# A change to a kernel

A Trainium2 kernel in raw Bass. Each change is traced through the code before it is run; then its result is given, and at the end why.

## The inputs

From the reference program:

~~~python
kernel_name = 'mk_perceiver_d2_seqx_r8_67aae6'
~~~

The reference program's inputs, by name, type and shape:

~~~text
x: float32 [1, 64, 128]
ctx_1024: float32 [1, 6272, 128]
mask_SxS2_ik0: int32 [64, 6272]
L0_xattn_W_q: float32 [128, 1024]
L0_xattn_W_k: float32 [128, 1024]
L0_xattn_W_v: float32 [128, 1024]
L0_xattn_W_o: float32 [1024, 128]
L0_attn_qkv: float32 [384, 128]
L0_attn_wo: float32 [128, 128]
L0_ffn_router_w: float32 [8, 128]
L0_ffn_gate_w: float32 [8, 512, 128]
L0_ffn_up_w: float32 [8, 512, 128]
L0_ffn_down_w: float32 [8, 128, 512]
L1_xattn_Wq: float32 [128, 1024]
L1_xattn_Wk: float32 [128, 1024]
L1_xattn_Wv: float32 [128, 1024]
L1_xattn_Wo: float32 [1024, 128]
L1_xattn_bo: float32 [128]
L1_attn_Wq: float32 [128, 128]
L1_attn_Wk: float32 [128, 128]
L1_attn_Wv: float32 [128, 128]
L1_attn_Wb: float32 [128, 4]
L1_attn_conv_w_q: float32 [128, 4]
L1_attn_conv_w_k: float32 [128, 4]
L1_attn_conv_w_v: float32 [128, 4]
L1_attn_fir_short_w: float32 [4, 32, 5]
L1_attn_fir_long_w: float32 [4, 32, 64]
L1_attn_mlp_w1: float32 [144, 128]
L1_attn_mlp_b1: float32 [128]
L1_attn_mlp_w2: float32 [128, 4]
L1_attn_mlp_b2: float32 [4]
L1_attn_logit_temp: float32 [1]
L1_attn_conv_res_logit: float32 [4]
L1_attn_rms_w: float32 [32]
L1_attn_Wo: float32 [128, 128]
L1_ffn_W_in: float32 [128, 512]
L1_ffn_b_in: float32 [512]
L1_ffn_W_out: float32 [512, 128]
L1_ffn_b_out: float32 [128]
~~~

## The kernel

This version passes the check below. Parts that the changes do not touch are left out, as marked.

~~~python
from contextlib import ExitStack
import numpy as np
import concourse.bass as bass
from concourse import mybir
P = 128
S = 64
D = 128
H = 16
DK = 64
PAIRS = H // 2
NK = 6272
KT = NK // P
CH = 7
TC = KT // CH
CK = TC * P
HALF = CK // 2
RT = H * S // P
EXPERTS = 8
FF = 512
FT = FF // P
AH, AD = 16, 8
DH, DD = 4, 32
FIR_S, FIR_L, TAPS = 5, 64, 4
SCALE_STEP = (CH - 1) * RT + 3
WARM = [0, 6, 6, 14, 6, 6]
FLOOR = 0.08
MASKED = -1e20
MASK_SLOTS = 5
NEVER = -1e30
LN_EPS = 1e-5
HALF_SCALE = 2.0 ** 15
CTX_SCALE = 2.0 ** 14
ROUND = 12582912.0
ALU = mybir.AluOpType
ACT = mybir.ActivationFunctionType
AX = mybir.AxisListType.X
F32 = mybir.dt.float32
BF16 = mybir.dt.bfloat16
F16 = mybir.dt.float16
I32 = mybir.dt.int32
U32 = mybir.dt.uint32
F32R = mybir.dt.float32r
CONST = {}
_at = 0
for _name, _width in [("ident", P), ("ones", P), ("block32", P), ("later", S), ("upto", S), ("head8", AH),
                      ("half", 2), ("cos", AD), ("sin", AD), ("head32", DH), ("iota8", EXPERTS),
                      ("power", 1)]:
    CONST[_name] = (_at, _at + _width)
    _at += _width
CONST_W = _at
PARAM = {}
# ... lines 52 to 57 left out
PARAM_W = _at
def constants():
    t = np.zeros((P, CONST_W), np.float32)
    def put(name, value):
        a, b = CONST[name]
        t[:, a:b] = value
# ... lines 64 to 70 left out
    put("head8", p // AD == np.arange(AH)[None])
    put("half", p // S == np.arange(2)[None])
    inv = (1.0 / 10000.0 ** (np.arange(0, AD, 2, dtype=np.float32) / AD)).astype(np.float32)
    ang = tok.astype(np.float32) * inv[None]
# ... lines 75 to 80 left out
def build(nc, dram):
    with ExitStack() as ctx:
        def sb(name, shape, dt=F32):
            return ctx.enter_context(nc.sbuf_tensor(name, shape, dt))
        sems = {}
        def sem(name):
            if name not in sems:
                sems[name] = ctx.enter_context(nc.semaphore(name))
            return sems[name]
        ps = ctx.enter_context(nc.psum_tensor("ps", [P, 8, 512], F32))
# ... lines 91 to 104 left out
        wq = sb("wq", [P, H * DK])
        wkT = sb("wkT", [P, PAIRS, D])
        wv = sb("wv", [P, H * DK])
        wo = sb("wo", [P, PAIRS, D])
# ... lines 109 to 117 left out
        wout = sb("wout", [P, FT, D])
        def C(name, rows=slice(0, P)):
            return cst[rows, CONST[name][0]:CONST[name][1]]
        def W(name, rows=slice(0, P)):
            return par[rows, PARAM[name][0]:PARAM[name][1]]
        ident = C("ident")
        regions = [[moe, EXPERTS * FF, 3 * EXPERTS * FF]]
        def late(rows, *shape):
            n = int(np.prod(shape))
            region = next(g for g in regions if g[2] - g[1] >= n)
            v = region[0][0:rows, region[1]:region[1] + n]
            region[1] += n
            return v.rearrange("p (a b) -> p a b", a=shape[0]) if len(shape) > 1 else v
        stats6 = sb("stats6", [P, 6])
        mv = sb("mv", [P, 2])
# ... lines 133 to 135 left out
        xnT = sb("xnT", [P, P])
        GT_hi = sb("GT_hi", [P, RT, P], F32R)
        GT_lo = sb("GT_lo", [P, RT, P], F32R)
        probs = sb("probs", [P, 2, CK])
# ... lines 140 to 147 left out
        U = sb("U", [P, RT, D])
        GT = U
        UT = sb("UT", [P, RT, P])
        OT = sb("OT", [P, PAIRS, 2, S])
        QT = OT[:, 0:4, :, :].rearrange("p j a s -> p (j a) s")
# ... lines 153 to 160 left out
        PT = probsT[:, 0, 0:4 * P].rearrange("p (j c) -> p j c", j=4)
# ... lines 162 to 173 left out
        meanw = sb("meanw", [P, EXPERTS])
        coef = sb("coef", [P, EXPERTS])
        share = sb("share", [P, 3, EXPERTS])
        sg = probs[:, :, 0:FT * S]
# ... lines 178 to 191 left out
        R = late(P, S)
        Z = ctxN[:, 0:S * S].rearrange("p (g c) -> p g c", g=8)
# ... lines 194 to 227 left out
        DMAS = {"x": 1, "cst": 1, "par": 1, "in0": 2, "out0": 2, "in1": 2, "out1": 2, "small_attn": 1, "experts": 3,
                "delta": 2, "ffn": 2}
        def loaded(eng, *names):
            for name in names:
                eng.wait_ge(sem("ld_" + name), 16 * DMAS[name])
        @block.sync
        def _(sp):
            def load(name, dst, src):
                sp.dma_start(dst, dram[src]).then_inc(sem("ld_" + name), 16)
            load("x", x[:], "x")
            load("cst", cst[:], "cst")
            for c in range(CH):
                keys, slot = slice(c * CK, (c + 1) * CK), c % MASK_SLOTS
                landed = sem(f"ld_chunk{c}")
                sp.dma_start(ctxT_raw[:, keys], dram["ctxT"][:, keys]).then_inc(landed, 16)
                if c >= MASK_SLOTS:
                    sp.wait_ge(sem("mask_ready"), c - MASK_SLOTS + 1)
                for a in range(2):
                    sp.dma_start(mask_raw[a * S:(a + 1) * S, slot * CK:(slot + 1) * CK],
                                 dram["mask"][:, keys]).then_inc(landed, 16)
                sp.dma_start(ctxN[:, keys], dram["ctxN"][:, keys]).then_inc(landed, 16)
                if c == 0:
                    load("par", par[:], "par")
            for name, t, src in (("out0", wv, "wv0"), ("out0", wo, "wo0"), ("ffn", win, "win"), ("ffn", wout, "wout"),
                                 ("small_attn", a_w, "a_w"), ("delta", d_w, "d_w"), ("delta", w1s, "w1s")):
                load(name, t[:], src)
            sp.wait_ge(sem("ctxT_ready"), CH)
            sp.wait_ge(sem("mask_ready"), CH)
            load("experts", gateT, "gateT")
            load("experts", upT, "upT")
            load("experts", downT, "downT")
            sp.wait_ge(sem("g_ready"), 1)
            load("in1", wq[:], "wq1")
            load("in1", wkT[:], "wkT1")
            sp.wait_ge(sem("y_ready"), 1)
            load("out1", wv[:], "wv1")
            load("out1", wo[:], "wo1")
            sp.wait_ge(sem("result"), 1)
            sp.dma_start(dram["out"], out_s).then_inc(sem("stored"), 16)
            sp.wait_ge(sem("stored"), 16)
        def flash_pe(pe, L):
            base = L * CH * RT
            scores_ready, exp_done = sem("scores_ready"), sem("exp_done")
            turned = [sem("turned_lo"), sem("turned_hi")]
            copied = [sem("copied_lo"), sem("copied_hi")]
            pv_done, u_added = sem("pv_done"), sem("u_added")
            def scores(c, r):
                n, b, first = c * RT + r, r % 2, isinstance(c, int) and c == 0
                if not (first and r < 2):
                    pe.wait_ge(exp_done if L else sem("masked"), base + n - 1)
                if r == 0 and L == 0:
                    pe.wait_ge(sem("ctxT_ready"), c + 1)
                for h in range(2):
                    out = ps[:, 2 * b + h, 0:HALF]
                    keys = bass.ds(c * CK + h * HALF, HALF)
                    pe.matmul(out, GT_hi[:, r, :], ctxT_hi[:, keys], start=True, stop=False)
                    pe.matmul(out, GT_hi[:, r, :], ctxT_lo[:, keys], start=False, stop=False)
                    ins = pe.matmul(out, GT_lo[:, r, :], ctxT_hi[:, keys], start=False, stop=True)
                ins.then_inc(scores_ready, 1)
            def turn(c, r):
                n, b, first = c * RT + r, r % 2, isinstance(c, int) and c == 0
                pe.wait_ge(exp_done, base + n + 1)
                for part, tiles in enumerate((range(0, 4), range(4, TC))):
                    if not (first and r == 0):
                        pe.wait_ge(copied[part], base + n)
                    for k in tiles:
                        ins = pe.transpose(ps[:, 4 + part, (k % 4) * P:(k % 4 + 1) * P],
                                           probs[:, b, k * P:(k + 1) * P], ident)
                    ins.then_inc(turned[part], 1)
            def pv(c, r):
                n, b, first = c * RT + r, r % 2, isinstance(c, int) and c == 0
                if L == 1:
                    pe.wait_ge(sem("uppers"), 2 * n + 2)
                    if first and r == 0:
                        pe.wait_ge(sem("ctx_parts"), CH)
                    if not (first and r < 2):
                        pe.wait_ge(u_added, base + n - 1)
                    parts = ctxN_parts[:, bass.ds(2 * c * CK, 2 * CK)]
                    for p_part, c_part in ((0, 0), (0, 1), (1, 0)):
# ... lines 307 to 309 left out
                        for k in range(TC):
                            ins = pe.matmul(ps[:, 6 + b, 0:D], probsT_parts[:, b, p_part, k * P:(k + 1) * P],
                                            parts[:, c_part * CK + k * D:c_part * CK + (k + 1) * D],
                                            start=(c_part == 0 and p_part == 0 and k == 0),
                                            stop=(p_part == 1 and k == TC - 1))
                    ins.then_inc(pv_done, 1)
                    return
                pe.wait_ge(copied[0], base + n + 1)
                pe.wait_ge(copied[1], base + n + 1)
                if not (first and r < 2):
                    pe.wait_ge(u_added, base + n - 1)
                if L == 0 and isinstance(n, int) and n == SCALE_STEP:
                    pe.wait_ge(sem("scale_diag"), 1)
                    pe.matmul(ps[:, 6 + b, D:2 * D], C("ones"), scale_diag, start=True, stop=True)
# ... lines 324 to 327 left out
            def chunk(c, last=False):
                for r in range(RT):
                    if r < RT - 2:
                        scores(c, r + 2)
                    elif not last:
                        scores(c + 1, r + 2 - RT)
                    pv(c, r)
                    if r < RT - 1:
                        turn(c, r + 1)
                    elif not last:
                        turn(c + 1, 0)
# ... lines 339 to 345 left out
        def flash_act(act, L):
# ... lines 347 to 349 left out
            def exps(c, r):
                n, b, first = c * RT + r, r % 2, isinstance(c, int) and c == 0
                act.wait_ge(nm_ready, base + n + 1)
                new = negmax[:, bass.ds(n + RT, 1)]
                act.activation(alpha[:, bass.ds(n, 1)], negmax[:, bass.ds(n, 1)], ACT.Exp, bias=new, scale=-1.0)
                pr = probs[:, b, :].rearrange("p (h k) -> p h k", h=2)
                if L and not (first and r < 2):
                    act.wait_ge(sem("turned_hi"), base + n - 1)
                act.activation(pr, ps[:, 2 * b:2 * b + 2, 0:HALF] if L else pr, ACT.Exp, bias=new, scale=DK ** -0.5,
                               accum_out=chunksum[:, bass.ds(n, 1)]).then_inc(exp_done, 1)
            def copy_lo(c, r):
                n, b, first = c * RT + r, r % 2, isinstance(c, int) and c == 0
                act.wait_ge(turned, base + n + 1)
                if not (first and r < 2):
                    act.wait_ge(pv_done, base + n - 1)
                if L == 1:
# ... lines 366 to 370 left out
                    return
                act.copy(probsT[:, b, 0:4 * P], ps[:, 4, :]).then_inc(copied, 1)
                if L == 0:
                    act.wait_ge(sem("turned_hi"), base + n + 1)
                    act.copy(probsT[:, b, 4 * P:CK], ps[:, 5, 0:(TC - 4) * P]).then_inc(sem("copied_hi"), 1)
            def chunk(c, last=False):
                for r in range(RT):
                    copy_lo(c, r)
                    if r < RT - 1:
                        exps(c, r + 1)
                    elif not last:
                        exps(c + 1, 0)
# ... lines 383 to 387 left out
        def flash_dve(dve, L):
# ... lines 389 to 392 left out
            def maximum(c, r):
                n, b, first = c * RT + r, r % 2, isinstance(c, int) and c == 0
                dve.wait_ge(scores_ready, base + n + 1)
                src = ps[:, 2 * b:2 * b + 2, 0:HALF]
                if L == 0:
                    if r == 0:
                        dve.wait_ge(sem("mask_ready"), c + 1)
                    if not (first and r < 2):
                        dve.wait_ge(sem("turned_hi"), base + n - 1)
                    masked = probs[:, b, :].rearrange("p (h k) -> p h k", h=2)
# ... lines 403 to 411 left out
            def add(c, r):
                n, b, first = c * RT + r, r % 2, isinstance(c, int) and c == 0
                dve.wait_ge(sem("exp_done"), base + n + 1)
                if not first:
                    dve.wait_ge(den_added, base + n - RT + 1)
                dve.scalar_tensor_tensor(den[:, r:r + 1], den[:, r:r + 1], alpha[:, bass.ds(n, 1)],
                                         chunksum[:, bass.ds(n, 1)], ALU.mult, ALU.add).then_inc(den_added, 1)
                dve.wait_ge(pv_done, base + n + 1)
                if L == 0 and isinstance(n, int) and n == SCALE_STEP:
                    dve.tensor_copy(scale_rows, ps[:, 6 + b, D:2 * D]).then_inc(sem("scale_rows"), 1)
                if not first:
                    dve.wait_ge(u_added, base + n - RT + 1)
                dve.scalar_tensor_tensor(U[:, r, :], U[:, r, :], alpha[:, bass.ds(n, 1)],
                                         ps[:, 6 + b, 0:D], ALU.mult, ALU.add).then_inc(u_added, 1)
            def scale(r):
                dve.wait_ge(den_added, base + (CH - 1) * RT + r + 1)
                dve.reciprocal(rden[:, r:r + 1], den[:, r:r + 1]).then_inc(sem("den_inverted"), 1)
                dve.wait_ge(u_added, base + (CH - 1) * RT + r + 1)
                dve.wait_ge(sem("den_inverted"), L * RT + r + 1)
                dve.tensor_scalar(U[:, r, :], U[:, r, :], rden[:, r:r + 1], None, ALU.mult).then_inc(
                    sem("u_scaled"), 1)
            def lowers(c, r):
                n, b = c * RT + r, r % 2
                for part, (a, w) in enumerate(((0, 4 * P), (4 * P, CK - 4 * P))):
                    dve.wait_ge(sem("uppers"), 2 * n + part + 1)
                    dve.scalar_tensor_tensor(probsT_parts[:, b, 1, a:a + w], ps[:, 4 + part, 0:w], HALF_SCALE,
                                             probsT_parts[:, b, 0, a:a + w], ALU.mult,
                                             ALU.subtract).then_inc(copied[part], 1)
            def chunk(c, first=False, last=False):
                for r in range(RT):
                    if r < RT - 1:
# ... lines 443 to 445 left out
                    if r > 0:
                        add(c, r - 1)
                    elif not first:
                        add(c - 1, RT - 1)
                    if L == 1:
                        lowers(c, r)
                    elif r == 1 and not last:
                        channel_max(c + 1)
                    elif r == 0 and last:
                        channel_scales()
                    if last and r > 0:
                        scale(r - 1)
            def channel_max(c):
                dve.wait_ge(sem("ctxT_ready"), c + 1)
                dve.tensor_reduce(ch_amax[:, bass.ds(c, 1)], ctxT_hi[:, bass.ds(c * CK, CK)].bitcast(F32), AX,
                                  ALU.max, apply_absolute_value=True).then_inc(sem("ch_max"), 1)
# ... lines 462 to 479 left out
            maximum(0, 0)
            chunk(0, first=True)
            with dve.Fori(1, CH - 1) as c:
                chunk(c)
# ... lines 484 to 486 left out
        def norm_dve(dve, seq, i):
            seq(dve.bn_stats(stats6[:], x[:]))
            seq(dve.bn_aggr(mv[:], stats6[:]))
            dve.tensor_scalar(veps[:], mv[:, 1:2], LN_EPS, None, ALU.add).then_inc(sem("ln_var"), 1)
            dve.wait_ge(sem("ln_rstd"), i + 1)
            dve.tensor_scalar(xn[:], x[:], mv[:, 0:1], rstd[:], ALU.subtract, ALU.mult).then_inc(sem("ln_xn"), 1)
            dve.wait_ge(sem("ln_turned"), i + 1)
            dve.tensor_copy(xnT[:], ps[:, 7, 0:P]).then_inc(sem("ln_xnT"), 1)
            dve.wait_ge(sem("ln_xnT"), i + 1)
        def norm_pool(pool, i):
            pool.wait_ge(sem("ln_var"), i + 1)
            pool.tensor_tensor(rstd[:], veps[:], C("power"), ALU.pow).then_inc(sem("ln_rstd"), 1)
        def stay_warm(pe, bank, k):
            for _ in range(k):
                pe.matmul(ps[:, bank, 0:P], ident, ident, start=True, stop=True)
        def norm_pe(pe, i):
            if i:
                stay_warm(pe, 2, WARM[i])
            pe.wait_ge(sem("ln_xn"), i + 1)
            pe.transpose(ps[:, 7, 0:P], xn[:], ident).then_inc(sem("ln_turned"), 1)
            stay_warm(pe, 2, 2)
        def fold_q_pe(pe, L, i, src):
            for j in range(PAIRS):
                ins = pe.matmul(ps[:, 0, j * S:(j + 1) * S], wq[:, j * P:(j + 1) * P], src[:, 0:S],
                                start=True, stop=True)
            ins.then_inc(sem("q_ready"), 1)
            pe.wait_ge(sem("q_copied"), i + 1)
            for j in range(PAIRS):
                for par_ in range(2):
                    rows = slice(par_ * DK, (par_ + 1) * DK)
                    ins = pe.matmul(ps[:, 1 + par_, j * S:(j + 1) * S], wkT[rows, j, :], QT[rows, j, :],
                                    start=True, stop=True)
            ins.then_inc(sem("g_ready"), 1)
        def fold_q_dve(dve, seq, i):
            dve.wait_ge(sem("q_ready"), i + 1)
            dve.tensor_copy(QT.rearrange("p j s -> p (j s)"), ps[:, 0, :]).then_inc(sem("q_copied"), 1)
            dve.wait_ge(sem("g_ready"), i + 1)
            if i == 2:
                dve.tensor_copy(GT[:, 0:4, :].rearrange("p r c -> p (r c)"), ps[:, 1, :]).then_inc(
                    sem("g_copied"), 1)
                return
            seq(dve.tensor_copy(GT_hi[:, 0:4, :].rearrange("p r c -> p (r c)"), ps[:, 1, :]))
            for half in range(2):
                if half == 1:
                    dve.wait_ge(sem("g_copied"), 3 * i + 2)
                hi = GT_hi[:, 4 * half:4 * half + 4, :].rearrange("p r c -> p (r c)").bitcast(F32)
                dve.tensor_tensor(GT_lo[:, 4 * half:4 * half + 4, :].rearrange("p r c -> p (r c)"),
                                  ps[:, 1 + half, :], hi, ALU.subtract).then_inc(sem("g_copied"), 1)
        def fold_q_act(act, i):
            act.wait_ge(sem("g_ready"), i + 1)
            act.copy((GT if i == 2 else GT_hi)[:, 4:8, :].rearrange("p r c -> p (r c)"), ps[:, 2, :]).then_inc(
                sem("g_copied"), 1)
        def project_pe(pe, L, i):
            pe.wait_ge(sem("ut_copied"), 2 * i + 2)
            for j in range(PAIRS):
                for par_ in range(2):
                    h, g = 2 * j + par_, par_ * PAIRS + j
                    ins = pe.matmul(ps[par_ * DK:(par_ + 1) * DK, 2, j * S:(j + 1) * S],
                                    wv[:, h * DK:(h + 1) * DK], UT[:, g // 2, (g % 2) * S:(g % 2 + 1) * S],
                                    start=True, stop=True)
            ins.then_inc(sem("o_ready"), 1)
            for j in range(PAIRS):
                if j % (PAIRS // 2) == 0:
                    pe.wait_ge(sem("o_copied"), 2 * i + 1 + j // (PAIRS // 2))
                ins = pe.matmul(ps[:, 3, 0:D], OT[:, j, :, :].rearrange("p a s -> p (a s)"), wo[:, j, :],
                                start=(j == 0), stop=(j == PAIRS - 1))
            ins.then_inc(sem("y_ready"), 1)
        def project_dve(dve, i):
            dve.wait_ge(sem("o_ready"), i + 1)
            for part in range(2):
                js = slice(part * PAIRS // 2, (part + 1) * PAIRS // 2)
                dve.tensor_copy(OT[:, js, :, :], ps[:, 2, :].rearrange("p (j s) -> p j s", j=PAIRS)[:, js, :]
                                .unsqueeze(2).broadcast_to([P, PAIRS // 2, 2, S])).then_inc(sem("o_copied"), 1)
            dve.wait_ge(sem("y_ready"), i + 1)
        def turn_u_pe(pe, L):
            for r in range(RT):
                pe.wait_ge(sem("u_scaled"), L * RT + r + 1)
                ins = pe.transpose(ps[:, r // 4, (r % 4) * P:(r % 4 + 1) * P], U[:, r, :], ident)
                if r % 4 == 3:
                    ins.then_inc(sem("u_turned"), 1)
        def turn_u_dve(dve, seq, L):
            dve.wait_ge(sem("u_turned"), 2 * L + 1)
            ut, src = UT[:, 0:4, :].rearrange("p r c -> p (r c)"), ps[:, 0, :]
            if L == 1:
                dve.tensor_scalar(ut, src, ch_back[:], None, ALU.mult).then_inc(sem("ut_copied"), 1)
            else:
                dve.tensor_copy(ut, src).then_inc(sem("ut_copied"), 1)
        def turn_u_act(act, L):
            act.wait_ge(sem("u_turned"), 2 * L + 2)
            ut, src = UT[:, 4:8, :].rearrange("p r c -> p (r c)"), ps[:, 1, :]
            if L == 1:
                act.activation(ut, src, ACT.Copy, scale=ch_back[:]).then_inc(sem("ut_copied"), 1)
            else:
                act.copy(ut, src).then_inc(sem("ut_copied"), 1)
        @block.tensor
        def _(pe):
            loaded(pe, "cst", "in0")
            norm_pe(pe, 0)
            pe.wait_ge(sem("ln_xnT"), 1)
            fold_q_pe(pe, 0, 0, xnT)
            stay_warm(pe, 6, 8)
            pe.wait_ge(sem("g_copied"), 3)
            flash_pe(pe, 0)
            turn_u_pe(pe, 0)
            loaded(pe, "out0")
            project_pe(pe, 0, 0)
            norm_pe(pe, 1)
            pe.wait_ge(sem("ln_xnT"), 2)
            loaded(pe, "small_attn")
            pe.matmul(ps[:, 0, 0:2 * D], xnT[:], a_w[:, 0:2 * D], start=True, stop=True)
            pe.matmul(ps[:, 1, 0:D], xnT[:], a_w[:, 2 * D:3 * D], start=True, stop=True).then_inc(sem("a_qkv"), 1)
            stay_warm(pe, 6, 6)
            pe.wait_ge(sem("a_rotated"), 1)
            pe.transpose(ps[:, 2, 0:P], qk[:, 0:D], ident)
            pe.transpose(ps[:, 2, P:2 * P], qk[:, D:2 * D], ident).then_inc(sem("a_turned"), 1)
            stay_warm(pe, 6, 6)
            pe.wait_ge(sem("a_kexp"), 1)
            for hh in range(2):
                ins = pe.matmul(ps[hh * S:(hh + 1) * S, 3, :], aqT[:, hh * S:(hh + 1) * S],
                                kexp[:, 8 * hh:8 * hh + 8, :], start=True, stop=True)
            ins.then_inc(sem("a_scores"), 1)
            stay_warm(pe, 6, 18)
            pe.wait_ge(sem("a_probs"), 1)
            for j in range(4):
                ins = pe.transpose(ps[:, 4, j * P:(j + 1) * P], sm[:, 2 * j:2 * j + 2, :].rearrange("p a t -> p (a t)"),
                                   ident)
            ins.then_inc(sem("a_pturned"), 1)
            pe.wait_ge(sem("a_pcopied"), 1)
            for hh in range(2):
                for j in range(4):
                    pr = 4 * hh + j
                    ins = pe.matmul(ps[0:S, 5, pr * 16:(pr + 1) * 16], PT[:, j, hh * S:(hh + 1) * S],
                                    vblk[:, pr, :, :].rearrange("p a d -> p (a d)"), start=True, stop=True)
            ins.then_inc(sem("a_out"), 1)
            pe.wait_ge(sem("a_ocopied"), 1)
            pe.transpose(ps[:, 6, 0:S], o_s[:], C("ident", slice(0, S))[:, 0:S]).then_inc(sem("a_oturned"), 1)
            pe.wait_ge(sem("a_oT"), 1)
            pe.matmul(ps[:, 5, 128:256], oT[:].rearrange("p a s -> p (a s)"), a_w[:, 3 * D:4 * D],
                      start=True, stop=True).then_inc(sem("a_y"), 1)
            norm_pe(pe, 2)
            pe.wait_ge(sem("ln_xnT"), 3)
            loaded(pe, "par", "experts")
            pe.matmul(ps[:, 0, 0:EXPERTS], xnT[:], W("router"), start=True, stop=True).then_inc(sem("m_logits"), 1)
            def gate_up(e):
                b = e % 2
                if e >= 2:
                    pe.wait_ge(sem("m_h"), e - 1)
                for w, bank in ((gateT, 2 + b), (upT, 4 + b)):
                    for f in range(FT):
                        ins = pe.matmul(ps[:, bank, f * S:(f + 1) * S], w[:, (e * FT + f) * P:(e * FT + f + 1) * P],
                                        xnT[:, 0:S], start=True, stop=True)
                    ins.then_inc(sem("m_gate" if bank < 4 else "m_up"), 1)
            def down(e):
                pe.wait_ge(sem("m_h"), e + 1)
                for f in range(FT):
                    ins = pe.matmul(ps[:, 6 + e // 4, (e % 4) * D:(e % 4 + 1) * D],
                                    hT[:, e % 2, f, :, :].rearrange("p a s -> p (a s)"), downT[:, e * FT + f, :],
                                    start=(f == 0), stop=(f == FT - 1))
                ins.then_inc(sem("m_down"), 1)
            gate_up(0)
            gate_up(1)
            pe.wait_ge(sem("m_chosen"), 1)
            pe.matmul(ps[:, 1, 0:2 * EXPERTS], C("ones", slice(0, S)), rt16[0:S, :], start=True,
                      stop=True).then_inc(sem("m_counts"), 1)
            for e in range(2, EXPERTS):
                down(e - 2)
                gate_up(e)
            down(EXPERTS - 2)
            down(EXPERTS - 1)
            norm_pe(pe, 3)
            pe.wait_ge(sem("ln_xnT"), 4)
            loaded(pe, "in1")
            fold_q_pe(pe, 1, 1, xnT)
            stay_warm(pe, 6, 8)
            pe.wait_ge(sem("g_copied"), 6)
            flash_pe(pe, 1)
            turn_u_pe(pe, 1)
            loaded(pe, "out1")
            project_pe(pe, 1, 1)
            pe.wait_ge(sem("o1_ready"), 1)
            pe.transpose(ps[:, 7, 0:P], o1, ident).then_inc(sem("o1_turned"), 1)
            pe.wait_ge(sem("o1T_ready"), 1)
            fold_q_pe(pe, 1, 2, o1T)
            pe.wait_ge(sem("g_copied"), 8)
            for r in range(RT):
                ins = pe.matmul(ps[:, 3, r * S:(r + 1) * S], GT[:, r, :], o1T[:, 0:S], start=True, stop=True)
            ins.then_inc(sem("b_scores"), 1)
            pe.wait_ge(sem("f_wq"), 2)
            for f in range(FT):
                ins = pe.transpose(ps[:, 5, f * P:(f + 1) * P], wqi[:, f, :], ident)
            ins.then_inc(sem("f_wturned"), 1)
            stay_warm(pe, 6, 10)
            pe.wait_ge(sem("b_probs"), 1)
            pe.wait_ge(sem("f_wcopied"), 1)
            for j in range(4):
                ins = pe.transpose(ps[:, 4, j * P:(j + 1) * P], sm[:, 2 * j:2 * j + 2, :].rearrange("p a t -> p (a t)"),
                                   ident)
            ins.then_inc(sem("b_pturned"), 1)
            pe.wait_ge(sem("b_pcopied"), 1)
            for jj in range(2):
                rows = slice(jj * S, (jj + 1) * S)
                pe.matmul(ps[:, jj, :], xn[rows, :], PT[rows, :, :].rearrange("p j c -> p (j c)"), start=True,
                          stop=True).then_inc(sem("b_u"), 1)
            project_pe(pe, 1, 2)
            norm_pe(pe, 4)
            pe.wait_ge(sem("ln_xnT"), 5)
            loaded(pe, "delta")
            for i in range(3):
                ins = pe.matmul(ps[:, 0, i * S:(i + 1) * S], d_w[:, i * D:(i + 1) * D], xnT[:, 0:S],
                                start=True, stop=True)
            ins.then_inc(sem("d_qkv"), 1)
            pe.matmul(ps[:, 1, 0:S], W("wb"), xnT[:, 0:S], start=True, stop=True).then_inc(sem("d_beta"), 1)
            pe.wait_ge(sem("d_sq"), 1)
            pe.matmul(ps[:, 2, 0:2 * S], C("block32"), sq, start=True, stop=True).then_inc(sem("d_norm"), 1)
            for g in range(8):
                pe.wait_ge(sem("d_z"), g + 1)
                w = S - 8 * g
                pe.matmul(ps[:, g, 0:8 * w], C("block32"), Z[:, g, 0:8 * w], start=True,
# ... lines 705 to 754 left out
        def _(pool):
            steps = [0]
            def pseq(ins):
                steps[0] += 1
                ins.then_inc(sem("pool_step"), 1)
                pool.wait_ge(sem("pool_step"), steps[0])
            pool.memset(den[:], 0.0).then_inc(sem("cleared"), 1)
            pool.memset(U[:], 0.0).then_inc(sem("cleared"), 1)
            pool.memset(negmax[:, 0:RT], 3e38).then_inc(sem("cleared"), 1)
            for i in range(3):
                pool.memset(qkv_pad[i][:, 0:TAPS - 1], 0.0).then_inc(sem("pads"), 1)
# ... lines 766 to 768 left out
            for c in range(CH):
# ... lines 770 to 773 left out
                pool.tensor_tensor(ctxT_lo[:, keys], ctxT_raw[:, keys], ctxT_hi[:, keys].bitcast(F32),
                                   ALU.subtract).then_inc(sem("ctxT_ready"), 1)
                pool.tensor_scalar(maskb[:, keys], mask_raw[:, slot * CK:(slot + 1) * CK], 0.0, MASKED,
                                   ALU.is_equal, ALU.mult).then_inc(sem("mask_ready"), 1)
# ... lines 778 to 781 left out
            def split_context(c):
                pool.wait_ge(sem("pv_done"), (c + 1) * RT)
                keys = slice(c * CK, (c + 1) * CK)
                pseq(pool.tensor_tensor(scaled.rearrange("p (k d) -> p k d", d=D),
                                        ctxN[:, keys].rearrange("p (k d) -> p k d", d=D),
                                        scale_rows.unsqueeze(1).broadcast_to([P, TC, D]), ALU.mult))
                upper, lower = (ctxN_parts[:, (2 * c + i) * CK:(2 * c + i + 1) * CK] for i in range(2))
                pseq(pool.tensor_copy(upper, scaled))
                pool.tensor_tensor(lower, scaled, upper, ALU.subtract).then_inc(sem("ctx_parts"), 1)
                pool.wait_ge(sem("ctx_parts"), c + 1)
            pool.wait_ge(sem("scale_rows"), 1)
            for c in range(2):
                split_context(c)
            for i in range(1, 5):
# ... lines 796 to 798 left out
                if i == 3:
                    pool.wait_ge(sem("u_turned"), 2)
                    pool.memset(den[:], 0.0).then_inc(sem("cleared"), 1)
                    pool.memset(U[:], 0.0).then_inc(sem("cleared"), 1)
                norm_pool(pool, i)
                if i == 2:
                    for c in range(4, CH):
                        split_context(c)
                if i == 3:
                    pool.wait_ge(sem("f_scales"), 1)
                    pool.wait_ge(sem("m_down"), EXPERTS)
                    for k, (w, q) in enumerate(((win, wqi), (wout, wqo))):
                        up, back = (wsc[:, m, k * FT:(k + 1) * FT].unsqueeze(2).broadcast_to([P, FT, D])
                                    for m in range(2))
                        pseq(pool.tensor_tensor(q, w[:], up, ALU.mult))
                        pseq(pool.tensor_scalar(q, q, ROUND, ROUND, ALU.add, ALU.subtract))
                        pseq(pool.tensor_scalar(q, q, -128.0, 127.0, ALU.max, ALU.min))
                        pool.tensor_tensor(q, q, back, ALU.mult).then_inc(sem("f_wq"), 1)
# ... lines 817 to 826 left out
            pseq(pool.tensor_tensor(firp, windows, W("fir_l").unsqueeze(1).broadcast_to([P, S, FIR_L]), ALU.mult))
            half = FIR_L // 2
            pool.tensor_tensor(firp[:, :, 0:half], firp[:, :, 0:half], firp[:, :, half:FIR_L],
                               ALU.add).then_inc(sem("d_firp"), 1)
            pool.wait_ge(sem("d_msq"), 1)
# ... lines 832 to 834 left out
        def _(act):
            steps = [0]
            def seq(ins):
                steps[0] += 1
                ins.then_inc(sem("act_step"), 1)
                act.wait_ge(sem("act_step"), steps[0])
            act.dma_start(wq[:], dram["wq0"]).then_inc(sem("ld_in0"), 16)
            act.dma_start(wkT[:], dram["wkT0"]).then_inc(sem("ld_in0"), 16)
            fold_q_act(act, 0)
            act.wait_ge(sem("cleared"), 3)
            flash_act(act, 0)
            turn_u_act(act, 0)
            act.wait_ge(sem("a_shifted"), 1)
            act.activation(sm, sm2, ACT.Exp, scale=float(1.0 / np.sqrt(AD))).then_inc(sem("a_exp"), 1)
            act.wait_ge(sem("a_pturned"), 1)
            act.copy(PT.rearrange("p j c -> p (j c)"), ps[:, 4, :]).then_inc(sem("a_pcopied"), 1)
            act.wait_ge(sem("m_nlog"), 1)
            act.activation(eprob[:], ps[:, 0, 0:EXPERTS], ACT.Exp, bias=nlog[:]).then_inc(sem("m_exp"), 1)
            for e in range(EXPERTS):
                act.wait_ge(sem("m_gate"), e + 1)
                if e >= 2:
                    act.wait_ge(sem("m_h"), e - 1)
                act.activation(sg[:, e % 2, :], ps[:, 2 + e % 2, 0:FT * S], ACT.Silu).then_inc(sem("m_silu"), 1)
            fold_q_act(act, 1)
            flash_act(act, 1)
            turn_u_act(act, 1)
            fold_q_act(act, 2)
            act.wait_ge(sem("b_shifted"), 1)
            act.activation(sm, sm2, ACT.Exp, scale=DK ** -0.5).then_inc(sem("b_exp"), 1)
            act.wait_ge(sem("b_pturned"), 1)
            act.copy(PT.rearrange("p j c -> p (j c)"), ps[:, 4, :]).then_inc(sem("b_pcopied"), 1)
            act.wait_ge(sem("b_u"), 2)
            act.copy(UT[:].rearrange("p (j a) c -> p j a c", a=2)[:, :, 1, :],
                     ps[:, 1, :].rearrange("p (j c) -> p j c", j=4)).then_inc(sem("ut_copied"), 1)
            act.wait_ge(sem("d_par0"), 1)
            seq(act.activation(tmpp[:, 1:2], tmpp[:, 0:1], ACT.Exp, scale=-1.0))
            act.activation(sres[:, 1, :], sres[:, 0, :], ACT.Exp, scale=-1.0).then_inc(sem("d_eres"), 1)
            act.wait_ge(sem("d_beta"), 1)
            act.activation(eb, ps[:, 1, 0:S], ACT.Exp, scale=-1.0).then_inc(sem("d_eb"), 1)
            act.activation(tmpp[:, 2:3], tmpp[:, 1:2], ACT.Ln, bias=1.0).then_inc(sem("d_ln"), 1)
            act.wait_ge(sem("d_conv"), 1)
            act.activation(vpad[:, FIR_L - 1:], cv[:, 2, :], ACT.Silu).then_inc(sem("d_v"), 1)
            act.activation(qkc, cv[:, 0:2, :], ACT.Silu).then_inc(sem("d_qk"), 1)
            act.wait_ge(sem("d_nrm"), 1)
            act.activation(rn.rearrange("p a t -> p (a t)"), nrm, ACT.Sqrt).then_inc(sem("d_sqrt"), 1)
            act.wait_ge(sem("d_l2"), 1)
            act.activation(st[:, :, :, 3].rearrange("p h b -> p b h"),
                           mom[:, 2, :].rearrange("p (b h) -> p b h", b=4), ACT.Sqrt).then_inc(sem("d_stats"), 1)
            act.wait_ge(sem("d_hidden"), 1)
            act.activation(hg.rearrange("p h t -> p (h t)"), ps[:, 4, 0:DH * S], ACT.Gelu,
                           bias=W("b1")).then_inc(sem("d_gelu"), 1)
            act.wait_ge(sem("d_gshift"), 1)
            act.activation(gsm[:], gsm[:], ACT.Exp).then_inc(sem("d_gexp"), 1)
            for f in range(FT):
                if f == 0:
                    act.wait_ge(sem("f_hidden"), 1)
                ins = act.activation(hid[:, f, :], ps[:, 3, f * S:(f + 1) * S], ACT.Gelu,
                                     bias=par[:, PARAM["b_in"][0] + f:PARAM["b_in"][0] + f + 1])
            ins.then_inc(sem("f_gelu"), 1)
        @block.vector
        def _(dve):
            steps = [0]
            def seq(ins):
                steps[0] += 1
                ins.then_inc(sem("dve_step"), 1)
                dve.wait_ge(sem("dve_step"), steps[0])
            loaded(dve, "x", "cst")
            norm_dve(dve, seq, 0)
            fold_q_dve(dve, seq, 0)
            dve.wait_ge(sem("cleared"), 3)
            flash_dve(dve, 0)
            turn_u_dve(dve, seq, 0)
# ... lines 907 to 919 left out
            seq(dve.tensor_tensor(vblk[:], ps[:, 1, 0:D].rearrange("p (j a d) -> p j a d", j=PAIRS, a=2),
                                  C("half").unsqueeze(1).unsqueeze(3).broadcast_to([P, PAIRS, 2, AD]), ALU.mult))
            dve.wait_ge(sem("a_turned"), 1)
            dve.tensor_copy(aqT, ps[:, 2, 0:P])
# ... lines 924 to 930 left out
            def shift(name):
                seq(dve.tensor_reduce(smx[:], sm2, AX, ALU.max))
                dve.tensor_tensor(sm2, sm2, smx[:].unsqueeze(2).broadcast_to([P, 8, S]),
                                  ALU.subtract).then_inc(sem(name), 1)
            def normalise(exp_name, name):
                dve.wait_ge(sem(exp_name), 1)
                seq(dve.tensor_reduce(ssum[:], sm, AX, ALU.add))
                seq(dve.reciprocal(smx[:], ssum[:]))
                dve.tensor_tensor(sm, sm, smx[:].unsqueeze(2).broadcast_to([P, 8, S]),
                                  ALU.mult).then_inc(sem(name), 1)
# ... lines 941 to 955 left out
            for k in range(2):
                dve.tensor_scalar(chosen[:, k, :], C("iota8"), topf[:, k:k + 1], None, ALU.is_equal)
                seq(dve.tensor_scalar(share[:, k, :], C("iota8"), topf[:, k:k + 1], top8[:, k:k + 1],
                                      ALU.is_equal, ALU.mult))
            dve.tensor_tensor(rt16[:, 0:EXPERTS], chosen[:, 0, :], chosen[:, 1, :], ALU.add)
            seq(dve.tensor_tensor(pairsum[:, 0:1], top8[:, 0:1], top8[:, 1:2], ALU.add))
            dve.tensor_tensor(share[:, 2, :], share[:, 0, :], share[:, 1, :], ALU.add)
            seq(dve.reciprocal(pairsum[:, 1:2], pairsum[:, 0:1]))
            dve.tensor_scalar(rt16[:, EXPERTS:], share[:, 2, :], pairsum[:, 1:2], None,
                              ALU.mult).then_inc(sem("m_chosen"), 1)
            def hidden(e):
                dve.wait_ge(sem("m_up"), e + 1)
                dve.wait_ge(sem("m_silu"), e + 1)
                if e >= 2:
                    dve.wait_ge(sem("m_down"), e - 1)
                for a in range(2):
                    ins = dve.tensor_tensor(hT[:, e % 2, :, a, :], sg[:, e % 2, :].rearrange("p (f s) -> p f s", f=FT),
                                            ps[:, 4 + e % 2, 0:FT * S].rearrange("p (f s) -> p f s", f=FT), ALU.mult)
                ins.then_inc(sem("m_h"), 1)
            hidden(0)
            hidden(1)
            dve.wait_ge(sem("m_counts"), 1)
            seq(dve.tensor_scalar(meanw[:], ps[:, 1, 0:EXPERTS], 1.0, None, ALU.max))
            seq(dve.reciprocal(coef[:], meanw[:]))
            seq(dve.tensor_tensor(meanw[:], coef[:], ps[:, 1, EXPERTS:2 * EXPERTS], ALU.mult))
            seq(dve.tensor_tensor(coef[:], meanw[:], rt16[:, 0:EXPERTS], ALU.mult))
            for e in range(2, EXPERTS):
                hidden(e)
            loaded(dve, "ffn")
            for i, w in enumerate((win, wout)):
                seq(dve.tensor_reduce(wamx[:, i * FT:(i + 1) * FT], w[:], AX, ALU.max, apply_absolute_value=True))
            seq(dve.tensor_scalar(wamx[:], wamx[:], 1e-8, None, ALU.max))
            seq(dve.reciprocal(wsc[:, 0, :], wamx[:]))
            seq(dve.tensor_scalar(wsc[:, 0, :], wsc[:, 0, :], 127.0, None, ALU.mult))
            dve.reciprocal(wsc[:, 1, :], wsc[:, 0, :]).then_inc(sem("f_scales"), 1)
            for e in range(EXPERTS):
                dve.wait_ge(sem("m_down"), EXPERTS if e >= 4 else 4)
                seq(dve.scalar_tensor_tensor(x[:], ps[:, 6 + e // 4, (e % 4) * D:(e % 4 + 1) * D], coef[:, e:e + 1],
                                             x[:], ALU.mult, ALU.add))
            norm_dve(dve, seq, 3)
            fold_q_dve(dve, seq, 1)
            dve.wait_ge(sem("cleared"), 5)
            flash_dve(dve, 1)
            turn_u_dve(dve, seq, 1)
            project_dve(dve, 1)
            seq(dve.tensor_tensor(o1, xn[:], ps[:, 3, 0:D], ALU.add))
            dve.tensor_tensor(o1, o1, W("bo"), ALU.add).then_inc(sem("o1_ready"), 1)
            dve.wait_ge(sem("o1_turned"), 1)
            dve.tensor_copy(o1T, ps[:, 7, 0:P]).then_inc(sem("o1T_ready"), 1)
            fold_q_dve(dve, seq, 2)
            dve.wait_ge(sem("b_scores"), 1)
            sc = ps[:, 3, :].rearrange("p (h t) -> p h t", h=8)
            seq(dve.tensor_reduce(smx[:], sc, AX, ALU.max))
            dve.tensor_tensor(sm2, sc, smx[:].unsqueeze(2).broadcast_to([P, 8, S]),
                              ALU.subtract).then_inc(sem("b_shifted"), 1)
            dve.wait_ge(sem("f_wturned"), 1)
            dve.tensor_copy(winq.rearrange("p f c -> p (f c)"), ps[:, 5, :]).then_inc(sem("f_wcopied"), 1)
            normalise("b_exp", "b_probs")
            dve.wait_ge(sem("b_u"), 1)
            dve.tensor_copy(UT[:].rearrange("p (j a) c -> p j a c", a=2)[:, :, 0, :],
                            ps[:, 0, :].rearrange("p (j c) -> p j c", j=4)).then_inc(sem("ut_copied"), 1)
            project_dve(dve, 2)
            seq(dve.tensor_tensor(x[:], x[:], ps[:, 3, 0:D], ALU.add))
            seq(dve.tensor_tensor(x[:], x[:], W("bo"), ALU.add))
            norm_dve(dve, seq, 4)
# ... lines 1021 to 1028 left out
            for k in range(TAPS):
                for i, name in enumerate(("conv_q", "conv_k", "conv_v")):
                    a = PARAM[name][0] + k
                    if k == 0:
                        ins = dve.tensor_scalar(cv[:, i, :], qkv_pad[i][:, k:k + S], par[:, a:a + 1], None, ALU.mult)
                    else:
                        ins = dve.scalar_tensor_tensor(cv[:, i, :], qkv_pad[i][:, k:k + S], par[:, a:a + 1],
                                                       cv[:, i, :], ALU.mult, ALU.add)
# ... lines 1037 to 1063 left out
            for k in range(FIR_S):
                a = PARAM["fir_s"][0] + k
                win_ = vpad[:, FIR_L - FIR_S + k:FIR_L - FIR_S + k + S]
                if k == 0:
                    seq(dve.tensor_scalar(loc[:, 0, :], win_, par[:, a:a + 1], None, ALU.mult))
                else:
                    seq(dve.scalar_tensor_tensor(loc[:, 0, :], win_, par[:, a:a + 1], loc[:, 0, :],
                                                 ALU.mult, ALU.add))
# ... lines 1072 to 1091 left out
            def stat(k):
                return st[:, :, :, k].rearrange("p h b -> p b h")
            def m16(k):
                return mom[:, k, :].rearrange("p (b h) -> p b h", b=4)
# ... lines 1096 to 1098 left out
            dve.tensor_scalar(stat(0), m16(0), 1.0, None, ALU.mult)
            seq(dve.tensor_tensor(c16, g16, mom[:, 0, :].unsqueeze(2).broadcast_to([S, 16, DD]), ALU.subtract))
            dve.tensor_scalar(stat(2), m16(1), 1.0 / DD, None, ALU.mult)
            seq(dve.tensor_tensor(cen, cen, cen, ALU.mult))
# ... lines 1103 to 1115 left out
            dve.tensor_tensor(gsm[:], gsm[:], gmx[:, 0, :].unsqueeze(2).broadcast_to([S, DH, 4]),
                              ALU.subtract).then_inc(sem("d_gshift"), 1)
            dve.wait_ge(sem("d_gexp"), 1)
            seq(dve.tensor_reduce(gmx[:, 0, :], gsm[:], AX, ALU.add))
# ... lines 1120 to 1144 left out
            def quantise(i, src, dst, name):
                dve.tensor_reduce(amx[:], src, mybir.AxisListType.XY if i else AX, ALU.max,
                                  apply_absolute_value=True).then_inc(sem("f_amx"), 1)
                dve.wait_ge(sem("f_amxT"), i + 1)
# ... lines 1149 to 1154 left out
                seq(dve.tensor_scalar(dst, src, qs[:, 1:2], ROUND, ALU.mult, ALU.add))
                seq(dve.tensor_scalar(dst, dst, ROUND, 32767.0, ALU.subtract, ALU.min))
                dve.tensor_scalar(dst, dst, -32768.0, qs[:, 2:3], ALU.max, ALU.mult).then_inc(sem(name), 1)
            quantise(0, xnT[:], xq, "f_xq")
# ... lines 1159 to 1163 left out
def kernel(**inputs):
    import concourse.bacc as bacc
    from concourse.bass_utils import run_bass_kernel_spmd
    a = {k: np.asarray(v) for k, v in inputs.items()}
    def rows(name, width):
        return np.broadcast_to(a[name].reshape(1, width), (P, width))
    par = {
# ... lines 1171 to 1173 left out
        "rms_w": np.tile(rows("L1_attn_rms_w", DD), (1, DH)), "bo": rows("L1_xattn_bo", D),
        "b_out": rows("L1_ffn_b_out", D), "b2": rows("L1_attn_mlp_b2", 4), "temp": rows("L1_attn_logit_temp", 1),
        "res": rows("L1_attn_conv_res_logit", DH), "wb": np.repeat(a["L1_attn_Wb"], DD, axis=1),
        "w2": a["L1_attn_mlp_w2"], "router": a["L0_ffn_router_w"].T,
    }
    def tiles(w):
        return w.reshape(-1, P, w.shape[1]).transpose(1, 0, 2)
# ... lines 1181 to 1194 left out
    for i, names in enumerate((("L0_xattn_W_q", "L0_xattn_W_k", "L0_xattn_W_v", "L0_xattn_W_o"),
                               ("L1_xattn_Wq", "L1_xattn_Wk", "L1_xattn_Wv", "L1_xattn_Wo"))):
        arrays[f"wq{i}"] = a[names[0]]
        arrays[f"wkT{i}"] = tiles(a[names[1]].T)
        arrays[f"wv{i}"] = a[names[2]]
        arrays[f"wo{i}"] = tiles(a[names[3]])
    nc = bacc.Bacc("TRN2", target_bir_lowering=False, num_devices=1)
    dram, feed = {}, {}
    for name, v in arrays.items():
        v = np.ascontiguousarray(v)
        feed[f"in_{name}"] = v
        dram[name] = nc.dram_tensor(f"in_{name}", v.shape, mybir.dt.from_np(v.dtype), kind="ExternalInput").ap()
    dram["out"] = nc.dram_tensor("out", (S, D), F32, kind="ExternalOutput").ap()
# ... lines 1208 to 1211 left out
~~~

## The check

Each version is built for the chip and then run in the instruction-level simulator with its race detector on. The run must end, and the outputs must be finite and agree with the reference within bounds. A version can fail by a data race, a semaphore race, a deadlock, NaN or inf, wrong values, a read of memory that it has not written, or a refusal by the build. The simulator fills memory that was never written with NaN and refuses most reads of bytes that still belong to an earlier tile.

## Change 1, to the kernel above

~~~diff
--- before.py
+++ after.py
@@ -22,6 +22,7 @@
 DH, DD = 4, 32
 FIR_S, FIR_L, TAPS = 5, 64, 4
 SCALE_STEP = (CH - 1) * RT + 3
+DOWN_AT = [(6 + e // 4, e % 4 * D) for e in range(EXPERTS - 1)] + [(0, D)]
 WARM = [0, 6, 6, 14, 6, 6]
 FLOOR = 0.08
 MASKED = -1e20
@@ -275,6 +276,8 @@
                 n, b, first = c * RT + r, r % 2, isinstance(c, int) and c == 0
                 if not (first and r < 2):
                     pe.wait_ge(exp_done if L else sem("masked"), base + n - 1)
+                if first and r == RT // 2:
+                    pe.wait_ge(sem("g_copied"), 3 * L + 3)
                 if r == 0 and L == 0:
                     pe.wait_ge(sem("ctxT_ready"), c + 1)
                 for h in range(2):
@@ -510,11 +513,12 @@
                 ins = pe.matmul(ps[:, 0, j * S:(j + 1) * S], wq[:, j * P:(j + 1) * P], src[:, 0:S],
                                 start=True, stop=True)
             ins.then_inc(sem("q_ready"), 1)
+            stay_warm(pe, 6, 5)
             pe.wait_ge(sem("q_copied"), i + 1)
             for j in range(PAIRS):
                 for par_ in range(2):
                     rows = slice(par_ * DK, (par_ + 1) * DK)
-                    ins = pe.matmul(ps[:, 1 + par_, j * S:(j + 1) * S], wkT[rows, j, :], QT[rows, j, :],
+                    ins = pe.matmul(ps[:, 4 + par_, j * S:(j + 1) * S], wkT[rows, j, :], QT[rows, j, :],
                                     start=True, stop=True)
             ins.then_inc(sem("g_ready"), 1)
         def fold_q_dve(dve, seq, i):
@@ -522,19 +526,19 @@
             dve.tensor_copy(QT.rearrange("p j s -> p (j s)"), ps[:, 0, :]).then_inc(sem("q_copied"), 1)
             dve.wait_ge(sem("g_ready"), i + 1)
             if i == 2:
-                dve.tensor_copy(GT[:, 0:4, :].rearrange("p r c -> p (r c)"), ps[:, 1, :]).then_inc(
+                dve.tensor_copy(GT[:, 0:4, :].rearrange("p r c -> p (r c)"), ps[:, 4, :]).then_inc(
                     sem("g_copied"), 1)
                 return
-            seq(dve.tensor_copy(GT_hi[:, 0:4, :].rearrange("p r c -> p (r c)"), ps[:, 1, :]))
+            seq(dve.tensor_copy(GT_hi[:, 0:4, :].rearrange("p r c -> p (r c)"), ps[:, 4, :]))
             for half in range(2):
                 if half == 1:
                     dve.wait_ge(sem("g_copied"), 3 * i + 2)
                 hi = GT_hi[:, 4 * half:4 * half + 4, :].rearrange("p r c -> p (r c)").bitcast(F32)
                 dve.tensor_tensor(GT_lo[:, 4 * half:4 * half + 4, :].rearrange("p r c -> p (r c)"),
-                                  ps[:, 1 + half, :], hi, ALU.subtract).then_inc(sem("g_copied"), 1)
+                                  ps[:, 4 + half, :], hi, ALU.subtract).then_inc(sem("g_copied"), 1)
         def fold_q_act(act, i):
             act.wait_ge(sem("g_ready"), i + 1)
-            act.copy((GT if i == 2 else GT_hi)[:, 4:8, :].rearrange("p r c -> p (r c)"), ps[:, 2, :]).then_inc(
+            act.copy((GT if i == 2 else GT_hi)[:, 4:8, :].rearrange("p r c -> p (r c)"), ps[:, 5, :]).then_inc(
                 sem("g_copied"), 1)
         def project_pe(pe, L, i):
             pe.wait_ge(sem("ut_copied"), 2 * i + 2)
@@ -580,12 +584,15 @@
                 act.copy(ut, src).then_inc(sem("ut_copied"), 1)
         @block.tensor
         def _(pe):
+            pe.wait_ge(sem("cleared"), 2)
+            for _ in range(12):
+                pe.matmul(ps[:, 6, 0:P], U[:, 0, :], U[:, 0, :], start=True, stop=True)
             loaded(pe, "cst", "in0")
             norm_pe(pe, 0)
             pe.wait_ge(sem("ln_xnT"), 1)
             fold_q_pe(pe, 0, 0, xnT)
             stay_warm(pe, 6, 8)
-            pe.wait_ge(sem("g_copied"), 3)
+            pe.wait_ge(sem("g_copied"), 2)
             flash_pe(pe, 0)
             turn_u_pe(pe, 0)
             loaded(pe, "out0")
@@ -639,7 +646,7 @@
             def down(e):
                 pe.wait_ge(sem("m_h"), e + 1)
                 for f in range(FT):
-                    ins = pe.matmul(ps[:, 6 + e // 4, (e % 4) * D:(e % 4 + 1) * D],
+                    ins = pe.matmul(ps[:, DOWN_AT[e][0], DOWN_AT[e][1]:DOWN_AT[e][1] + D],
                                     hT[:, e % 2, f, :, :].rearrange("p a s -> p (a s)"), downT[:, e * FT + f, :],
                                     start=(f == 0), stop=(f == FT - 1))
                 ins.then_inc(sem("m_down"), 1)
@@ -658,13 +665,15 @@
             loaded(pe, "in1")
             fold_q_pe(pe, 1, 1, xnT)
             stay_warm(pe, 6, 8)
-            pe.wait_ge(sem("g_copied"), 6)
+            pe.wait_ge(sem("g_copied"), 5)
             flash_pe(pe, 1)
             turn_u_pe(pe, 1)
             loaded(pe, "out1")
             project_pe(pe, 1, 1)
+            stay_warm(pe, 6, 3)
             pe.wait_ge(sem("o1_ready"), 1)
             pe.transpose(ps[:, 7, 0:P], o1, ident).then_inc(sem("o1_turned"), 1)
+            stay_warm(pe, 6, 2)
             pe.wait_ge(sem("o1T_ready"), 1)
             fold_q_pe(pe, 1, 2, o1T)
             pe.wait_ge(sem("g_copied"), 8)
@@ -675,7 +684,7 @@
             for f in range(FT):
                 ins = pe.transpose(ps[:, 5, f * P:(f + 1) * P], wqi[:, f, :], ident)
             ins.then_inc(sem("f_wturned"), 1)
-            stay_warm(pe, 6, 10)
+            stay_warm(pe, 6, 14)
             pe.wait_ge(sem("b_probs"), 1)
             pe.wait_ge(sem("f_wcopied"), 1)
             for j in range(4):
@@ -979,19 +988,28 @@
             seq(dve.reciprocal(coef[:], meanw[:]))
             seq(dve.tensor_tensor(meanw[:], coef[:], ps[:, 1, EXPERTS:2 * EXPERTS], ALU.mult))
             seq(dve.tensor_tensor(coef[:], meanw[:], rt16[:, 0:EXPERTS], ALU.mult))
-            for e in range(2, EXPERTS):
-                hidden(e)
+            def add_experts(es, done):
+                dve.wait_ge(sem("m_down"), done)
+                for e in es:
+                    bank, col = DOWN_AT[e]
+                    seq(dve.scalar_tensor_tensor(x[:], ps[:, bank, col:col + D], coef[:, e:e + 1], x[:], ALU.mult,
+                                                 ALU.add))
+            hidden(2)
+            hidden(3)
             loaded(dve, "ffn")
             for i, w in enumerate((win, wout)):
                 seq(dve.tensor_reduce(wamx[:, i * FT:(i + 1) * FT], w[:], AX, ALU.max, apply_absolute_value=True))
+                hidden(4 + i)
             seq(dve.tensor_scalar(wamx[:], wamx[:], 1e-8, None, ALU.max))
             seq(dve.reciprocal(wsc[:, 0, :], wamx[:]))
             seq(dve.tensor_scalar(wsc[:, 0, :], wsc[:, 0, :], 127.0, None, ALU.mult))
             dve.reciprocal(wsc[:, 1, :], wsc[:, 0, :]).then_inc(sem("f_scales"), 1)
-            for e in range(EXPERTS):
-                dve.wait_ge(sem("m_down"), EXPERTS if e >= 4 else 4)
-                seq(dve.scalar_tensor_tensor(x[:], ps[:, 6 + e // 4, (e % 4) * D:(e % 4 + 1) * D], coef[:, e:e + 1],
-                                             x[:], ALU.mult, ALU.add))
+            hidden(6)
+            add_experts(range(0, 3), 4)
+            hidden(7)
+            add_experts(range(3, 4), 4)
+            add_experts(range(4, 7), 7)
+            add_experts(range(7, 8), 8)
             norm_dve(dve, seq, 3)
             fold_q_dve(dve, seq, 1)
             dve.wait_ge(sem("cleared"), 5)
~~~

### Trace

1. The hunks, in order.
 - `DOWN_AT`: experts 0-3 at bank 6 columns 0/128/256/384, 4-6 at bank 7 columns 0/128/256, 7 at bank 0 columns 128:256.
 - `scores`: a new wait on `g_copied` at `first and r == RT // 2`.
 - `fold_q_pe/dve/act`: G moves from banks 1, 2 to banks 4, 5; five warm matmuls go to bank 6 after `q_ready`.
 - Start of the tensor block: wait `cleared` 2, then twelve matmuls of `U[:, 0, :]` into bank 6. The waits before flash drop from 3 to 2 and from 6 to 5.
 - `down` uses `DOWN_AT`; more `stay_warm` calls on bank 6.
 - Vector block: `hidden(e)`, the weight maxima and the expert adds are interleaved, with `m_down` waits 4, 4, 7, 8.

2. `DOWN_AT` is evaluated at module level, after `EXPERTS = 8` and `D = 128`. Its list has 7 + 1 = 8 entries. Each slot is 128 fp32 columns within one 512-column bank, so all are legal matmul outputs.

3. The start block. Pool issues `memset(den)`, `memset(U)`, `memset(negmax)`, each adding 1 to `cleared`. Can 2 be reached without U being written? A Pool instruction completes only when all eight cores are done, and each core takes its shares in order, so the second increment means den and U. The next `cleared` increments (4 and 5) come after `pool.wait_ge(sem("u_turned"), 2)`, so they cannot meet this wait.
 U is F32 and 128 wide: stationary 128x128, moving 128x128, output `ps[:, 6, 0:P]`. The first later writer of U is vector `add(0, 0)`, after `pv_done` 1. That increment comes from a later PE matmul, and the Trainium skill's TensorE page states that matmuls start and complete in program order. The read of U is therefore over. Bank 6 has no reader yet.

4. The g_copied counts. For i = 0, DVE copies GT_hi 0:4 under `seq`, then subtract half 0 gives +1; ACT copies GT_hi 4:8 for +1; DVE half 1 waits `3 * i + 2` = 2 and gives +1. Which increments can meet PE's wait of 2? Only half 0 and the ACT copy, since the third is behind its own wait for 2. So rows 0-3 of GT_hi and GT_lo are ready. For i = 1 the count starts at 3, the wait is 5, and the same two meet it.
 PE's scores for r = 0..3 read rows 0-3. With RT = 8, `scores(0, 4)` waits 3 * L + 3 = 3 or 6 before reading row 4. It is called from `chunk(0)` at r = 2 through `scores(c, r + 2)`, with integer c, or `first` could not hold for the other startup exemptions. Half 1 depends on nothing that PE issues after the wait, so no cycle forms.

5. Banks while half 1 may still run. DVE half 1 reads `ps[:, 4 + half, :]` = bank 5. PE's first scores write banks 0, 1 (b = 0) and 2, 3 (b = 1); the eight warm matmuls write bank 6. None is bank 5. Bank 0's reader, the QT copy, is closed by `q_copied`.
 The ACT copy reads bank 5 while DVE reads bank 4, and half 1 takes bank 5 only after the ACT increment.

6. Does `turn(0, 0)`, which writes banks 4 and 5 without a `copied` wait, overtake half 1? The flash prologue is left out, so its place relative to the `scores(0, 4)` wait cannot be quoted. However, `turn` itself has `pe.wait_ge(exp_done, base + n + 1)`. Exp waits `nm_ready`, and the maxima are taken in the vector `maximum(0, 0)`, issued after `fold_q_dve` on the same queue; the increment line in `maximum` is left out. The skill's queue text calls VectorE strict FIFO, and a next op starts once the eight-stage pipe has emptied, so half 1 has finished its PSUM read by then. The stale-read warning there concerns a following op reading fresh SBUF data, which is not this case. The chain holds for L = 0 and L = 1 alike.

7. Older users of banks 4, 5 and 6 at the folds.
 - i = 1: `hidden(7)` was the last reader of bank 5 and `hidden(6)` of bank 4; both precede `norm_dve(…, 3)`, and PE waits `ln_xnT` 4. Bank 6's expert reads precede it too.
 - i = 2: `turn_u_pe` waited for every `u_scaled`, behind every `u_added`, so the probability copies and bank 6 and 7 reads are finished.
 - After i = 2, PE waits `g_copied` 8 = 6 + 2 before `wqi` transposes reach bank 5 and PT transposes reach bank 4.
 - The new warm groups around `o1_ready` write bank 6 while DVE reads banks 3 or 7.

8. The MoE interleave, by semaphore. PE runs gate_up 0, 1, counts, then down(e-2), gate_up(e).
 - `hidden(2)` needs m_up 3 and m_down 1; down(0) needs m_h 1, given.
 - `hidden(4)` needs m_down 3, from down(2) at e = 4, which needs m_h 3.
 - `hidden(6)` needs m_up 7 and m_down 5: down(4) needs m_h 5 from `hidden(4)`.
 - `add_experts(range(0, 3), 4)` then passes at once.
 - `hidden(7)` needs m_down 6; down(5) needs m_h 6 and gate_up(7) needs m_h 6, both given by `hidden(5)`.
 - m_down 7 needs m_h 7, and 8 needs m_h 8, both issued before those adds. No deadlock.

9. Bank collisions in the adds. Experts 0-3 are read from bank 6 after m_down 4; PE then writes bank 7 and banks 2-5. Experts 4-6 are read from bank 7 after m_down 7, while PE may run down(7), now in bank 0. That closes the collision the old location would have had. Expert 7 is read after m_down 8; `norm_pe(pe, 3)` meanwhile warms bank 2, whose silu reads are closed by m_h 8. Its bank 7 transpose waits `ln_xn` 4.
 Bank 0's logits are consumed before `m_chosen`, hence before m_h 8, and clearing bank 0's bits hurts no open group.

10. Data on the vector engine. Each add is under `seq`, in the order 0..7, so x gets the same sums. `coef` is finished under `seq`. `loaded(dve, "ffn")` is earlier, but SP issues those loads before its `ctxT_ready` wait. Are `wamx` and `wsc` possibly in the `late` region over upT or downT, now written while experts run? Their declarations are left out; `wamx[:]` is used like an own tensor, and no printed line puts either there.

11. Forecast: a pass. The riskiest new access is the bank 5 write of `turn(0, 0)` against DVE half 1, closed by `pe.wait_ge(exp_done, base + n + 1)` through the vector queue. The residual risks are a data race there or at the unseen placement of `wamx` and `wsc`.

Verdict before the run: it passes the check (chance of passing: 88 in 100).

### Result

The version passed the check.

## Why change 1 passed

A near version failed with a data race:

~~~text
PsumBankConflict: PSUM bank conflict (core 0): PE WRITE(ps) and the earlier DVE READ(ps) both use PSUM bank 2, partitions 0-31, and nothing orders them: the earlier instruction is DVE instruction #9 and engine PE is only synchronized with DVE instructions through #8.
Prior Instruction I-3629 : DVE TensorTensor wait:S[g_copied]>=2 out=[dt.float32r@GT_lo_set+512:[[1024, 128], [1, 512]]] in=[dt.float32@ps_set+1024:[[4096, 128], [1, 512]], dt.float32@GT_hi_set+512:[[1024, 128], [1, 512]]] op=AluOpType.subtract  update:S[g_copied]++1
[cut]
~~~

From that version to this one:

~~~diff
--- before.py
+++ after.py
@@ -519,5 +519,5 @@
                 for par_ in range(2):
                     rows = slice(par_ * DK, (par_ + 1) * DK)
-                    ins = pe.matmul(ps[:, 1 + par_, j * S:(j + 1) * S], wkT[rows, j, :], QT[rows, j, :],
+                    ins = pe.matmul(ps[:, 4 + par_, j * S:(j + 1) * S], wkT[rows, j, :], QT[rows, j, :],
                                     start=True, stop=True)
             ins.then_inc(sem("g_ready"), 1)
@@ -527,8 +527,8 @@
             dve.wait_ge(sem("g_ready"), i + 1)
             if i == 2:
-                dve.tensor_copy(GT[:, 0:4, :].rearrange("p r c -> p (r c)"), ps[:, 1, :]).then_inc(
+                dve.tensor_copy(GT[:, 0:4, :].rearrange("p r c -> p (r c)"), ps[:, 4, :]).then_inc(
                     sem("g_copied"), 1)
                 return
-            seq(dve.tensor_copy(GT_hi[:, 0:4, :].rearrange("p r c -> p (r c)"), ps[:, 1, :]))
+            seq(dve.tensor_copy(GT_hi[:, 0:4, :].rearrange("p r c -> p (r c)"), ps[:, 4, :]))
             for half in range(2):
                 if half == 1:
@@ -536,8 +536,8 @@
                 hi = GT_hi[:, 4 * half:4 * half + 4, :].rearrange("p r c -> p (r c)").bitcast(F32)
                 dve.tensor_tensor(GT_lo[:, 4 * half:4 * half + 4, :].rearrange("p r c -> p (r c)"),
-                                  ps[:, 1 + half, :], hi, ALU.subtract).then_inc(sem("g_copied"), 1)
+                                  ps[:, 4 + half, :], hi, ALU.subtract).then_inc(sem("g_copied"), 1)
         def fold_q_act(act, i):
             act.wait_ge(sem("g_ready"), i + 1)
-            act.copy((GT if i == 2 else GT_hi)[:, 4:8, :].rearrange("p r c -> p (r c)"), ps[:, 2, :]).then_inc(
+            act.copy((GT if i == 2 else GT_hi)[:, 4:8, :].rearrange("p r c -> p (r c)"), ps[:, 5, :]).then_inc(
                 sem("g_copied"), 1)
         def project_pe(pe, L, i):
~~~

The easiest place to break was the lowered wait, `pe.wait_ge(sem("g_copied"), 2)`. With it PE enters flash while DVE's second subtract, the one behind `dve.wait_ge(sem("g_copied"), 3 * i + 2)`, may still be reading G from PSUM.

The near version shows what happens if G stays in banks 1 and 2. Its message names that very subtract: wait `g_copied`>=2, input at `ps_set+1024`, which is bank 2 (1024 / 512), output `GT_lo_set+512`, rows 4 to 7. A PE write to bank 2 met it, with PE synchronized only through DVE instruction #8. The PE instruction is cut; likely it is `scores` for r = 1, which writes `ps[:, 2 * b + h, 0:HALF]` with b = 1, banks 2 and 3.

The passing version puts G in banks 4 and 5: `ps[:, 4 + par_, ...]` and `ps[:, 4 + half, :]`. The early scores write banks 0 to 3 and the warm matmuls bank 6. Before `scores` reads row 4, `pe.wait_ge(sem("g_copied"), 3 * L + 3)` demands the third increment. In the original kernel the wait for 3 protected banks 1 and 2. The deciding rule, from the message and the PSUM page, is that two engines' accesses to one bank and quadrant must be ordered.

On a chip. No chip run of this version is shown, and a pass in the simulator leaves that open.

The trace in hindsight. The forecast was right. Step 5 decided it: bank 5 for the late subtract against banks 0 to 3 for the first scores and 6 for the warm matmuls. Step 4's counts hold: 2 and 5 are met by half 0 and the ACT copy alone, and 3 and 6 guard row 4. No step's conclusion is false, but one ground in step 6 is too broad: a Vector op that is not held starts before the pipe has emptied, so what carries the step is the in-order Vector queue, with exp behind the maximum. Step 6 also rests partly on left-out lines (the flash prologue and the increment in `maximum`), as it says; the pass settles that doubt for the simulator. Step 10's doubt about where `wamx` and `wsc` lie rests on unprinted declarations; the run reported no race there. Step 9's reason for moving expert 7 to bank 0, a collision with the bank 7 adds, is not run.

To carry over. When a wait is lowered so that PE starts before another engine has finished reading PSUM, list the banks and quadrants that the late reader still uses and those that PE writes before its next wait that covers that reader, directly or through another engine; they must be disjoint, and the operands the late instruction produces need such a wait before first use.
